# A change to a kernel

A Trainium2 kernel in raw Bass. Each change is traced through the code before it is run; then its result is given, and at the end why.

## The inputs

From the reference program:

~~~python
kernel_name = 'mk_vit_tower_d4_tok_img768_r4_55145c'
~~~

The reference program's inputs, by name, type and shape:

~~~text
x: float32 [16, 3, 128, 128]
L0_tok_weight: float32 [192, 768]
L0_tok_bias: float32 [192]
L0_attn_W_qkv: float32 [192, 576]
L0_attn_b_qkv: float32 [576]
L0_ffn_gate_w: float32 [192, 16]
L0_ffn_gate_b: float32 [16]
L0_ffn_fc1_w: float32 [16, 192, 384]
L0_ffn_fc1_b: float32 [16, 384]
L0_ffn_ln_w: float32 [16, 384]
L0_ffn_ln_b: float32 [16, 384]
L0_ffn_fc2_w: float32 [16, 384, 192]
L0_ffn_fc2_b: float32 [16, 192]
L1_attn_Wqkv_w: float32 [576, 192]
L1_attn_Wqkv_b: float32 [576]
L1_attn_Wproj_w: float32 [192, 192]
L1_attn_Wproj_b: float32 [192]
L1_ffn_Wr: float32 [16, 192]
L1_ffn_W1: float32 [16, 192, 768]
L1_ffn_b1: float32 [16, 768]
L1_ffn_W2: float32 [16, 768, 192]
L1_ffn_b2: float32 [16, 192]
L2_attn_fc1_w: float32 [96, 192]
L2_attn_fc1_b: float32 [96]
L2_attn_convA_w: float32 [64, 96]
L2_attn_convA_b: float32 [64]
L2_attn_convB_w: float32 [96, 64]
L2_attn_convB_b: float32 [96]
L2_attn_qkv_w: float32 [288, 96]
L2_attn_qkv_b: float32 [288]
L2_attn_rpb: float32 [4, 9, 9]
L2_attn_proj_w: float32 [96, 96]
L2_attn_proj_b: float32 [96]
L2_attn_fc2_w: float32 [192, 96]
L2_attn_fc2_b: float32 [192]
L2_ffn_gate_w: float32 [32, 192]
L2_ffn_W1: float32 [32, 192, 512]
L2_ffn_b1: float32 [32, 512]
L2_ffn_W2: float32 [32, 512, 512]
L2_ffn_b2: float32 [32, 512]
L2_ffn_W3: float32 [32, 512, 64]
L2_ffn_b3: float32 [32, 64]
L2_ffn_Wl: float32 [32, 64, 192]
L2_ffn_bl: float32 [32, 192]
L3_attn_norm1_w: float32 [192]
L3_attn_w_in: float32 [192, 780]
L3_attn_conv_w: float32 [384, 4]
L3_attn_w_bc: float32 [384, 96]
L3_attn_D_skip: float32 [6]
L3_attn_w_out: float32 [384, 192]
L3_attn_norm2_w: float32 [192]
L3_attn_ff_w1: float32 [192, 768]
L3_attn_ff_b1: float32 [768]
L3_attn_ff_w2: float32 [768, 192]
L3_attn_ff_b2: float32 [192]
L3_ffn_w1: float32 [512, 192, 16]
L3_ffn_w2: float32 [192, 512, 16]
~~~

## The kernel

This version passes the check below. Parts that the changes do not touch are left out, as marked.

~~~python
from contextlib import ExitStack
import concourse.bass as bass
from concourse import mybir
F32 = mybir.dt.float32
I32 = mybir.dt.int32
U32 = mybir.dt.uint32
ALU = mybir.AluOpType
ACT = mybir.ActivationFunctionType
AX_X = mybir.AxisListType.X
P = 128
D = 192
DC = 96
N_TOK = 1024
NT = N_TOK // P
# ... lines 15 to 28 left out
class Chain:
    def __init__(self, eng, sem):
        self.eng, self.sem, self.n, self.base = eng, sem, 0, 0
    def __call__(self, ins):
        ins.then_inc(self.sem, 1)
        self.n += 1
        self.eng.wait_ge(self.sem, self.base + self.n)
class Tower:
    pass
def sems(nc, ctx, prefix, *names):
    handles = [ctx.enter_context(nc.semaphore(f"{prefix}_{n}")) for n in names]
    def clear():
        for handle in handles:
            nc.gpsimd.sem_clear(handle)
    if prefix not in ("m0", "m1", "m2"):
        ctx.callback(clear)
    return handles
def wait_alone(eng, sem, value, waited):
    eng.wait_ge(sem, value)
    eng.sem_inc(waited, 1)
def tokens_stage(nc, T, patches, loads):
    with ExitStack() as ctx:
        xs = ctx.enter_context(nc.sbuf_tensor("tok_x", [P, 6, N_TOK], F32))
        s_x = sems(nc, ctx, "tok", *[f"patches{k}" for k in range(6)])
        s_mm, s_h, s_z = sems(nc, ctx, "tok", "products", "h", "zeros")
        norm = Norm(nc, T, ctx, "n0", lambda t: (t, 2 * P))
        with nc.Block() as block:
            @block.sync
            def _(sp):
                sp.dma_start(T.w["tok_w"][:, :, :], loads["tok_w"][1]).then_inc(T.loaded["tok_w"], 16)
                for k in range(1, 6, 2):
                    sp.dma_start(xs[:, k, :], patches[:, k, :]).then_inc(s_x[k], 16)
                for name, (dst, src) in loads.items():
                    if name != "tok_w":
                        sp.dma_start(dst, src).then_inc(T.loaded[name], 16)
            @block.scalar
            def _(act):
# ... lines 66 to 68 left out
                for name in ("tok_b", "consts", "a0_w"):
                    act.wait_ge(T.loaded[name], 16)
                for slots in (T.slots_x, T.slots_y):
                    act.dma_start(slots.rearrange("(n p) d -> p n d", p=P),
                                  T.zeros[:, :].unsqueeze(1).to_broadcast([P, slots.shape[0] // P, D])
# ... lines 74 to 80 left out
            def _(pe):
                pe.wait_ge(T.loaded["tok_w"], 16)
                for k in range(6):
                    pe.wait_ge(s_x[k], 16)
                    for t in range(NT):
                        mm = pe.matmul(T.ps[:, t, 0:D], xs[:, k, t * P:(t + 1) * P], T.w["tok_w"][:, k, :],
                                       start=(k == 0), stop=(k == 5))
                        if k == 5:
                            mm.then_inc(s_mm, 1)
# ... lines 90 to 95 stand in the diff
                dve.memset(T.ones[:, :], 1.0)
                dve.memset(T.power[:, :], -0.5)
                norm.eng = dve
                dve.memset(T.xT[DC:DC + 1, 0, :], 1.0)
                dve.memset(T.aT[DC:DC + 1, 0, :], 1.0)
                dve.wait_ge(T.loaded["tok_b"], 16)
                for t in range(NT):
                    dve.wait_ge(s_mm, t + 1)
                    dve.tensor_tensor(T.h[:, t, :], T.ps[:, t, 0:D], T.w["tok_b"][:, :], ALU.add).then_inc(s_h, 1)
                    dve.wait_ge(s_h, t + 1)
# ... lines 106 to 113 stand in the diff
        self.s_st, self.s_mv, self.s_var, self.s_rstd, self.s_xn, self.s_tp, self.s_cp = sems(
            nc, ctx, name, "stats", "moments", "variance", "rstd", "xn", "transposed", "copied")
        if rms_weight is not None:
            self.ms, self.rrms, self.xr = sb("ms", [P, NT]), sb("rrms", [P, NT]), sb("xr", [P, NT, D])
# ... lines 118 to 141 stand in the diff
        if self.weight is not None:
            dve.scalar_tensor_tensor(self.ms[:, t:t + 1], self.rstd[:, t:t + 1], self.rstd[:, t:t + 1],
                                     self.mv[:, t, 1:2], ALU.mult, ALU.mult).then_inc(self.s_sq, 1)
        dve.tensor_scalar(T.xn[:, t, :], T.h[:, t, :], self.mv[:, t, 0:1], self.rstd[:, t:t + 1],
                          ALU.subtract, ALU.mult).then_inc(self.s_xn, 1)
        if self.weight is not None:
            dve.wait_ge(self.s_sq, t + 1)
            dve.tensor_scalar(self.ms[:, t:t + 1], self.ms[:, t:t + 1], 1e-6, None, ALU.add).then_inc(self.s_ms, 1)
    def _scale(self, t):
        self.eng.wait_ge(self.s_xn, t + 1)
        self.eng.wait_ge(self.s_rrms, t + 1)
        self.eng.tensor_scalar(self.xr[:, t, :], self.T.xn[:, t, :], self.rrms[:, t:t + 1], None,
                               ALU.mult).then_inc(self.s_xr, 1)
# ... lines 155 to 158 left out
    def pool_rms(self, pool, t):
        power = self.T.power[:, 0:1]
        if self.weight is not None:
            pool.wait_ge(self.s_ms, t + 1)
            pool.tensor_tensor(self.rrms[:, t:t + 1], self.ms[:, t:t + 1], power, ALU.pow).then_inc(self.s_rrms, 1)
    def pe(self, pe, t):
        T, (bank, col) = self.T, self.place(t)
        pe.wait_ge(self.s_xn if self.weight is None else self.s_xr, t + 1)
        if t >= self.reuse:
            pe.wait_ge(self.s_cp, t - self.reuse + 1)
        src = T.xn if self.weight is None else self.xr
# ... lines 170 to 175 stand in the diff
            act.wait_ge(T.loaded["a3_norm1"], 16)
            act.wait_ge(T.loaded["a3_norm2"], 16)
        for t in range(NT):
            bank, col = self.place(t)
            act.wait_ge(self.s_tp, t + 1)
            if self.weight is None:
                act.activation(T.xT[0:DC, :, t * P:(t + 1) * P],
                               T.ps[0:DC, bank, col:col + 2 * P].rearrange("p (c n) -> p c n", c=2),
                               ACT.Copy).then_inc(self.s_cp, 1)
                continue
            act.activation(T.xT[0:DC, 0, t * P:(t + 1) * P], T.ps[0:DC, bank, col:col + P], ACT.Copy,
                           scale=self.weight[:, 0:1])
# ... lines 188 to 196 stand in the diff
                norm.eng = dve
                for t in range(NT):
                    norm.dve(t)
                norm.dve_end()
            @block.gpsimd
            def _(pool):
                for t in range(NT):
                    norm.pool(pool, t)
                    norm.pool_rms(pool, t)
            @block.scalar
            def _(act):
                norm.act(act)
            @block.tensor
# ... lines 210 to 215 stand in the diff
        sb = lambda n, s: ctx.enter_context(nc.sbuf_tensor(f"a0_{n}", s, F32))
        qk = sb("qk", [DC, 4, N_TOK])
        v = sb("v", [P, NT, D])
        logit = sb("logit", [P, NT, P])
# ... lines 220 to 222 left out
        total = sb("total", [P, NT])
        inv = sb("inv", [P, NT])
# ... lines 225 to 231 stand in the diff
                pe.wait_ge(T.loaded["a0_w"], 16)
                for o in range(4):
                    for half in range(2):
                        cols = slice(half * HALF, (half + 1) * HALF)
                        pe.matmul(T.ps[0:DC, 2 * o + half, :], T.w["a0_w"][:, 0, o * DC:(o + 1) * DC],
                                  T.xT[:, 0, cols], start=True, stop=False)
                        pe.matmul(T.ps[0:DC, 2 * o + half, :], T.w["a0_w"][0:DC, 1, o * DC:(o + 1) * DC],
                                  T.xT[0:DC, 1, cols], start=False, stop=True).then_inc(s_qkmm, 1)
                for t in range(NT):
                    pe.wait_ge(s_qk, t + 1)
                    pe.matmul(T.ps[:, t, 0:D], T.xT[:, 0, t * P:(t + 1) * P], T.w["a0_w"][:, 0, 2 * D:3 * D],
                              start=True, stop=False)
                    pe.matmul(T.ps[:, t, 0:D], T.xT[0:DC, 1, t * P:(t + 1) * P], T.w["a0_w"][0:DC, 1, 2 * D:3 * D],
# ... lines 245 to 251 left out
                for t in range(NT):
                    pe.wait_ge(s_e, t + 1)
                    pe.transpose(T.ps[:, t, P:2 * P], prob[:, t, :], T.ident).then_inc(s_t, 1)
                for t in range(NT):
                    pe.wait_ge(s_pT, t + 1)
                    pe.matmul(T.ps[:, t, 2 * P:2 * P + D], probT[:, t, :], v[:, t, :],
# ... lines 258 to 263 stand in the diff
                    norm.pool(pool, t)
            @block.scalar
            def _(act):
# ... lines 267 to 270 left out
                for t in range(NT):
                    act.wait_ge(s_l, t + 1)
                    act.activation(prob[:, t, :], logit[:, t, :], ACT.Exp, bias=top[:, t:t + 1],
                                   accum_out=total[:, t:t + 1]).then_inc(s_e, 1)
# ... lines 275 to 279 left out
            def _(dve):
                chain = Chain(dve, s_c)
                norm.eng = dve
# ... lines 283 to 285 left out
                for t in range(NT):
                    dve.wait_ge(s_smm, t + 1)
                    chain(dve.scalar_tensor_tensor(logit[:, t, :], T.ps[:, t, 0:P], scale, T.block_mask,
                                                   ALU.mult, ALU.add))
                    dve.tensor_reduce(top[:, t:t + 1], logit[:, t, :], AX_X, ALU.max,
                                      negate=True).then_inc(s_l, 1)
                dve.wait_ge(s_e, NT)
# ... lines 293 to 300 left out
def windowed_attention(nc, T, name, scores, scale, bias, heads, width, v, first_key_tile, ctxs):
    blocks = 12 // heads
    W = 384
    with ExitStack() as ctx:
        sb = lambda n, s: ctx.enter_context(nc.sbuf_tensor(f"{name}_{n}", s, F32))
        logit = sb("logit", [P, 2, 4, W])
        shifted = sb("shifted", [P, 2, 4 * W])
# ... lines 308 to 311 left out
        s_c, s_s, s_l, s_m, s_sh, s_e, s_t, s_pT, s_o, s_a = sems(
            nc, ctx, name, "chain", "scores", "logits", "maxima", "shifted", "exps", "transposed", "probT",
            "products", "contexts")
        with nc.Block() as block:
            @block.tensor
            def _(pe):
# ... lines 318 to 324 left out
                def turn(t):
                    pe.wait_ge(s_e, t + 1)
# ... lines 327 to 355 left out
            def _(dve):
# ... lines 357 to 364 left out
                for t in range(NT):
                    dve.wait_ge(s_s, t + 1)
                    if t >= 2:
                        dve.wait_ge(s_sh, t - 1)
# ... lines 369 to 380 left out
            def _(pool):
                for t in range(NT):
                    pool.wait_ge(s_m, t + 1)
                    if t >= 2:
                        pool.wait_ge(s_e, t - 1)
                    pool.tensor_tensor(shifted[:, t % 2, :].rearrange("p (h k) -> p h k", h=heads),
# ... lines 387 to 389 left out
                                       ALU.subtract).then_inc(s_sh, 1)
            @block.scalar
            def _(act):
                def exps(t):
                    act.wait_ge(s_sh, t + 1)
                    if t >= 2:
                        act.wait_ge(s_t, 3 * (t - 1))
                    act.activation(prob[:, t % 2, :, :].rearrange("p b k -> p (b k)"), shifted[:, t % 2, :],
                                   ACT.Exp).then_inc(s_e, 1)
# ... lines 399 to 408 left out
def attention1_stage(nc, T):
    H, W = 12, 16
    with ExitStack() as ctx:
# ... lines 412 to 416 left out
        s_qmm, s_q, s_vmm, s_v, s_one, s_qh = sems(nc, ctx, "a1p", "q_products", "q", "v_products", "v", "ones",
                                                   "q_heads")
        with nc.Block() as block:
            @block.tensor
            def _(pe):
                pe.wait_ge(T.loaded["a1_w"], 16)
                pe.wait_ge(T.loaded["a1_proj"], 16)
                for c in range(2):
                    for half in range(2):
# ... lines 426 to 428 left out
                        pe.matmul(T.ps[0:DC, 2 * c + half, :], T.w["a1_w"][0:DC, 1, c * DC:(c + 1) * DC],
                                  T.xT[0:DC, 1, cols], start=False, stop=True).then_inc(s_qmm, 1)
                for t in range(NT):
                    if t >= 4:
                        pe.wait_ge(s_v, t - 3)
                    pe.matmul(T.ps[:, 4 + t % 4, 0:D], T.xT[:, 0, t * P:(t + 1) * P], T.w["a1_w"][:, 0, :],
                              start=True, stop=False)
                    pe.matmul(T.ps[:, 4 + t % 4, 0:D], T.xT[0:DC, 1, t * P:(t + 1) * P], T.w["a1_w"][0:DC, 1, :],
# ... lines 437 to 460 left out
            return qT[:, c, t * P:(t + 1) * P], q_head[:, c, j:j + 3, t * P:(t + 1) * P]
        windowed_attention(nc, T, "a1", scores, float(W) ** -0.5,
# ... lines 463 to 469 stand in the diff
                for t in range(NT):
# ... lines 471 to 473 left out
                for t in range(NT):
# ... lines 475 to 477 left out
                    pe.matmul(T.ps[:, t, 2 * P:2 * P + D], T.aT[0:DC, 1, t * P:(t + 1) * P],
# ... lines 479 to 484 stand in the diff
                    norm.pool(pool, t)
# ... lines 486 to 494 left out
            def _(dve):
                norm.eng = dve
                for t in range(NT):
                    dve.wait_ge(s_mm, t + 1)
# ... lines 499 to 502 left out
                norm.dve_end()
def attention2_stage(nc, T, a):
    H, W, M = 4, 24, 64
    first_key_tile = lambda t: min(max(t - 1, 0), NT - 3)
    kind = lambda t: 0 if t == 0 else 2 if t == NT - 1 else 1
    with ExitStack() as ctx:
# ... lines 509 to 519 left out
        s_b, s_f, s_xs, s_am, s_a, s_bm, s_p, s_g, s_qm, s_q, s_km, s_k, s_vm, s_v, s_one = sems(
            nc, ctx, "a2p", "bias", "fc1_products", "fc1", "convA_products", "convA", "convB_products",
            "pre", "gelu", "q_products", "q", "k_products", "k_heads", "v_products", "v", "ones")
        with nc.Block() as block:
# ... lines 524 to 528 left out
            def _(pe):
                for n in ("a2_fc1", "a2_convA", "a2_convB", "a2_qkv", "a2_proj", "a2_fc2", "a2_cols"):
                    pe.wait_ge(T.loaded[n], 16)
# ... lines 532 to 594 left out
            return qT[:, t * P:(t + 1) * P], k_head[:, g, k0:k0 + 384]
        windowed_attention(nc, T, "a2", scores, float(W) ** -0.5, lambda t: bias[:, kind(t), :, :],
# ... lines 597 to 603 stand in the diff
                for t in range(NT):
                    mm = pe.transpose(T.ps[0:DC, t // 4, (t % 4) * P:(t % 4 + 1) * P], ctxs[:, t, :], T.ident)
# ... lines 606 to 611 left out
                for t in range(NT):
# ... lines 613 to 615 left out
                    pe.matmul(T.ps[:, 4 + t % 4, 0:D], gT[:, t * P:(t + 1) * P], T.w["a2_fc2"][:, :],
                              start=True, stop=True).then_inc(s_mm, 1)
                    if t >= 4:
# ... lines 619 to 624 stand in the diff
                    norm.pool(pool, t)
            @block.scalar
# ... lines 627 to 636 left out
            def _(dve):
                dve.tensor_tensor(T.h[:, :, :], T.h[:, :, :], T.xn[:, :, :], ALU.add).then_inc(s_hx, 1)
                dve.wait_ge(s_hx, 1)
                norm.eng = dve
                for t in range(NT):
                    dve.wait_ge(s_mm, t + 1)
                    dve.tensor_tensor(T.h[:, t, :], T.ps[:, 4 + t % 4, 0:D], T.h[:, t, :],
                                      ALU.add).then_inc(s_h, 1)
                    dve.wait_ge(s_h, t + 1)
# ... lines 646 to 652 stand in the diff
        most = (N_TOK * self.C + experts * (P - 1)) // P
        self.tiles = -(-most // 4) * 4
class ExpertWeights:
    def __init__(self, nc, ctx, m, arrays):
        self.m, self.arrays = m, arrays
        self.bufs = [ctx.enter_context(nc.sbuf_tensor(f"{m.name}e_w{n}", [w.shape[1], U, w.shape[2]], F32))
                     for n, w in enumerate(arrays)]
        self.s_in = [sems(nc, ctx, f"{m.name}e_w{n}", *[f"in{u}" for u in range(U)]) for n in range(len(arrays))]
    def load(self, sp, n, tile, u, s_used=None, times=None):
        expert = sp.value_load(self.m.expert_of[0:1, tile], min_val=0, max_val=self.m.E - 1)
        if s_used is not None:
            sp.wait_ge(s_used, times)
        sp.dma_start(self.bufs[n][:, u, :], self.arrays[n][bass.ds(expert, 1), :, :].rearrange("a p n -> p (a n)")
                     ).then_inc(self.s_in[n][u], 16)
    def load_first(self, sp):
# ... lines 668 to 674 stand in the diff
        sb = lambda n, s, dt=F32: ctx.enter_context(nc.sbuf_tensor(f"{name}r_{n}", s, dt))
        logit = sb("logit", [P, NT, E])
        prob = sb("prob", [P, NT, E])
# ... lines 678 to 681 left out
        pick = sb("pick", [P, C, NT, E])
        taken = sb("taken", [P, NT, E])
        totals = sb("totals", [P, NT, E])
        before = sb("before", [P, NT + 1, E])
        n_tiles = sb("n_tiles", [P, E])
        more = sb("more", [P, E, NT])
        ends = sb("ends", [P, E])
        zeros = sb("zeros", [P, E])
        start = sb("start", [P, E])
        slot = sb("slot", [P, NT, E])
        slot_of = sb("slot_of", [P, C, NT, E])
        slot_f = sb("slot_f", [P, C, NT])
# ... lines 694 to 715 stand in the diff
                both = taken[:, :, :].rearrange("p t e -> p (t e)")
                pe.matmul(T.ps[:, 1, 0:NT * E], T.consts[:, C_LT:C_LT + P], both, start=True, stop=True)
                pe.matmul(T.ps[:, 2, 0:NT * E], T.ones[:, :], both, start=True, stop=True).then_inc(s_rk, 1)
                if meanwhile:
                    meanwhile["pe"](pe)
            @block.scalar
            def _(act):
                act.wait_ge(s_sh, 1)
                act.activation(prob[:, :, :], logit[:, :, :], ACT.Exp).then_inc(s_e, 1)
                if meanwhile:
                    meanwhile["act"](act)
            @block.sync
            def _(sp):
                if meanwhile:
                    meanwhile["sync"](sp)
                sp.wait_ge(s_map, 1)
                weights.load_first(sp)
# ... lines 733 to 740 stand in the diff
                dve.tensor_tensor(logit[:, :, :], logit[:, :, :], over_experts(small[:, 0, :]),
                                  ALU.subtract).then_inc(s_sh, 1)
                dve.wait_ge(s_e, 1)
# ... lines 744 to 758 left out
                if m.renormalise:
# ... lines 760 to 764 left out
                chain(dve.tensor_tensor(taken[:, :, :], pick[:, 0, :, :], pick[:, 1, :, :], ALU.add))
                for k in range(2, C):
                    chain(dve.tensor_tensor(taken[:, :, :], taken[:, :, :], pick[:, k, :, :], ALU.add))
                dve.sem_inc(s_tk, 1)
                dve.wait_ge(s_rk, 1)
# ... lines 770 to 789 left out
                dve.tensor_copy(m.slots[:, :, :], slot_f[:, :, :]).then_inc(s_sl, 1)
# ... lines 791 to 799 left out
                dve.tensor_copy(m.expert_of[:, :], map_f[:, :]).then_inc(s_map, 1)
# ... lines 801 to 811 left out
            def _(pool):
                pool.wait_ge(s_sl, 1)
                pool.wait_ge(T.s_cleared, 32)
                for t in range(NT):
                    for k in range(C):
                        pool.indirect_dma_start(
                            T.slots_x, bass.IndirectOffsetOnAxis(m.slots[:, k, t:t + 1], 0),
                            T.xn[:, t, :], None).then_inc(m.s_scattered, 16)
                pool.wait_ge(m.s_scattered, 16 * NT * C)
def combine_stage(nc, T, m, norm_name, plus_x, bias=None, rms_weight=None):
    E = m.E
    with ExitStack() as ctx:
        y = ctx.enter_context(nc.sbuf_tensor(f"{m.name}c_y", [P, NT, m.C, D], F32))
        s_c, s_h = sems(nc, ctx, f"{m.name}c", "chain", "h")
        norm = Norm(nc, T, ctx, norm_name, lambda t: (2 + t % 2, 0), reuse=2, rms_weight=rms_weight)
        if bias is not None:
            b = ctx.enter_context(nc.sbuf_tensor(f"{m.name}c_b", [E, D], F32))
            gatesT = ctx.enter_context(nc.sbuf_tensor(f"{m.name}c_gatesT", [E, N_TOK], F32))
            s_b, s_tp, s_gT, s_bm = sems(nc, ctx, f"{m.name}b", "bias", "transposed", "gatesT", "bias_products")
        with nc.Block() as block:
            if bias is not None:
# ... lines 833 to 836 left out
            def _(pe):
                if bias is not None:
                    for t in range(NT):
                        mm = pe.transpose(T.ps[0:E, t // 4, (t % 4) * P:(t % 4 + 1) * P], m.gates[:, t, :], T.ident)
# ... lines 841 to 843 left out
                    for t in range(NT):
                        pe.wait_ge(s_gT, t // 4 + 1)
                        if t >= 4:
                            pe.wait_ge(s_h, t - 3)
                        pe.matmul(T.ps[:, 4 + t % 4, 0:D], gatesT[:, t * P:(t + 1) * P], b[:, :],
# ... lines 849 to 854 stand in the diff
                    for i in range(2):
                        act.wait_ge(s_tp, i + 1)
                        act.activation(gatesT[:, i * HALF:(i + 1) * HALF], T.ps[0:E, i, :], ACT.Copy).then_inc(s_gT, 1)
                norm.act(act)
            @block.gpsimd
            def _(pool):
                for t in range(NT):
                    for k in range(m.C):
                        pool.indirect_dma_start(
                            y[:, t, k, :], None, T.slots_y,
                            bass.IndirectOffsetOnAxis(m.slots[:, k, t:t + 1], 0)).then_inc(m.s_gathered[t], 16)
# ... lines 866 to 875 left out
            def _(dve):
                chain = Chain(dve, s_c)
                if plus_x:
                    chain(dve.tensor_tensor(T.h[:, :, :], T.h[:, :, :], T.xn[:, :, :], ALU.add))
                norm.eng = dve
                if bias is not None:
# ... lines 882 to 893 left out
U = 4
LAG = 2
def pipelined(eng, m, steps, at_end=None):
# ... lines 897 to 916 left out
class Loop:
    def __init__(self, i, first):
        self.i, self.first = i, first
    def after(self, u, times=1, back=0):
        return self.i * (U * times) + (u + 1 - back) * times
def expert_loop(nc, T, m, weights, layers):
    name = m.name
    with ExitStack() as ctx:
# ... lines 925 to 928 left out
        s_x = sems(nc, ctx, f"{name}e", *[f"x{u}" for u in range(U)])
        s_out = m.s_stored
        s_tp, s_xs, s_1, s_ymm, s_y, s_one = sems(
# ... lines 932 to 991 left out
def moe1(nc, T, a):
    m = T.m1
    F, FC = 768, 6
    def layers(S):
        xsT, (w1, w2) = S["xsT"], S["bufs"]
        h1 = S["ctx"].enter_context(nc.sbuf_tensor("m1_h1", [P, U, F], F32))
        s_1, s_g = S["s_1"], sems(nc, S["ctx"], "m1x", "gelu")[0]
# ... lines 999 to 1029 left out
        return {"pe": [(1, layer1), (0, S["turn_x"]), (2, layer2)], "act": [(1, gelu)],
                "dve": [(0, S["copy_x"]), (2, S["copy_y"])], "pool": [(2, S["store_y"])],
# ... lines 1032 to 1038 stand in the diff
    m = T.m2
    F, FC, B = 512, 4, 64
    W3 = FC * F
    B2 = W3 + FC * B
    def layers(S):
        xsT, (w1, w23, wl) = S["xsT"], S["bufs"]
        sb = lambda n, s: S["ctx"].enter_context(nc.sbuf_tensor(f"m2_{n}", s, F32))
        h1, h2, z = sb("h1", [P, U, F]), sb("h2", [P, U, F]), sb("z", [B + 1, U, P])
        s_1 = S["s_1"]
        s_g1, s_2, s_g2, s_3, s_z, s_one = sems(nc, S["ctx"], "m2x", "gelu1", "layer2", "gelu2",
# ... lines 1049 to 1102 left out
        return {"pe": [(2, layer2), (1, layer1), (0, S["turn_x"]), (2, layer34)],
                "act": [(2, gelu2), (1, gelu1)],
                "dve": [(0, S["copy_x"]), (2, add_b3), (2, S["copy_y"])],
# ... lines 1106 to 1112 stand in the diff
    sb = lambda n, s: ctx.enter_context(nc.sbuf_tensor(f"sh_{n}", s, F32))
    w1, w2 = sb("w1", [DC + 1, 2 * F]), sb("w2", [P, e_w2.shape[2]])
    g, hT = sb("g", [P, NT, F]), sb("hT", [P, 2, F])
    stats, mv, var, root, rstd = sb("stats", [P, NT, 6]), sb("mv", [P, NT, 2]), sb("var", [P, NT]), \
        sb("root", [P, NT]), sb("rstd", [P, NT])
    s_w1, s_w2, s_1, s_g, s_c, s_var, s_root, s_n, s_t, s_hT, s_2, s_h = sems(
# ... lines 1119 to 1123 left out
    def layer1(pe):
        pe.wait_ge(s_w1, 16)
        for t in range(NT):
# ... lines 1127 to 1129 left out
            pe.matmul(out, T.xT[:, 0, t * P:(t + 1) * P], w1[:, 0:F], start=True, stop=False)
            pe.matmul(out, T.xT[0:DC, 1, t * P:(t + 1) * P], w1[0:DC, F:2 * F], start=False, stop=True
# ... lines 1132 to 1167 left out
        chain = Chain(dve, s_c)
# ... lines 1169 to 1186 left out
def moe0(nc, T, a):
# ... lines 1188 to 1191 left out
    def layers(S):
        xsT, (w1, w2) = S["xsT"], S["bufs"]
        sb = lambda n, s: S["ctx"].enter_context(nc.sbuf_tensor(f"m0_{n}", s, F32))
        g, gn, hT = sb("g", [P, U, F]), sb("gn", [P, U, F]), sb("hT", [P, U, F])
        stats, mv, rstd, power = sb("stats", [P, U, 6]), sb("mv", [P, U, 2]), sb("rstd", [P, U]), sb("power", [P, 1])
        s_1 = S["s_1"]
        s_g, s_st, s_mv, s_var, s_r, s_n, s_t, s_hT, s_pw, s_waited = sems(
# ... lines 1199 to 1236 left out
        def moments(dve, at, tiles):
            for u in tiles:
                dve.wait_ge(s_g, at.after(u))
                dve.bn_stats(stats[:, u, :], g[:, u, :]).then_inc(s_st, 1)
            for u in tiles:
                wait_alone(dve, s_st, at.after(u), s_waited)
                dve.bn_aggr(mv[:, u, :], stats[:, u, :]).then_inc(s_mv, 1)
# ... lines 1244 to 1260 left out
                "dve": [(1, moments), (0, S["copy_x"]), (1, normalise), (2, S["copy_y"])],
                "pool": [(1, inverse_root), (2, S["store_y"])], "dve_first": dve_first}
# ... lines 1263 to 1269 stand in the diff
def rms_stage(nc, T, name, weight):
    with ExitStack() as ctx:
# ... lines 1272 to 1274 left out
        s_c, s_sq, s_ms, s_r, s_xr, s_tp, s_cp = sems(nc, ctx, name, "chain", "squares", "mean_square", "rstd",
                                                      "xr", "transposed", "copied")
        with nc.Block() as block:
# ... lines 1278 to 1289 left out
            def _(dve):
                chain = Chain(dve, s_c)
                chain(dve.memset(power[:, :], -0.5))
                dve.wait_ge(s_sq, NT)
                dve.wait_ge(T.loaded["a3_norm1"], 16)
                dve.wait_ge(T.loaded["a3_norm2"], 16)
                dve.tensor_scalar(ms[:, :], ms[:, :], 1.0 / D, 1e-6, ALU.mult, ALU.add).then_inc(s_ms, 1)
                dve.wait_ge(s_r, 1)
                for t in range(NT):
                    dve.tensor_scalar(xr[:, t, :], T.xn[:, t, :], rstd[:, t:t + 1], None,
                                      ALU.mult).then_inc(s_xr, 1)
                for t in range(NT):
                    dve.wait_ge(s_tp, t + 1)
                    for c in range(2):
                        dve.tensor_scalar(T.xT[0:DC, c, t * P:(t + 1) * P], T.ps[0:DC, t, c * P:(c + 1) * P],
                                          weight[:, c:c + 1], None, ALU.mult).then_inc(s_cp, 1)
                dve.wait_ge(s_cp, 2 * NT)
            @block.tensor
            def _(pe):
                for t in range(NT):
                    pe.wait_ge(s_xr, t + 1)
# ... lines 1311 to 1313 left out
def mixer_stage(nc, T, a):
    H, HD, DI, NS = 6, 64, 384, 8
    LANES = H * 16
    with ExitStack() as ctx:
# ... lines 1318 to 1326 left out
        with ExitStack() as inner:
# ... lines 1328 to 1343 left out
            (s_c, s_vm, s_vp, s_pm, s_par, s_pd, s_gm, s_g, s_tap, s_cm, s_v, s_bm, s_bcc, s_n, s_r, s_bn, s_tp,
             s_ev, s_zero, s_um, s_u, s_in, s_ab, s_e, s_l, s_part, s_G, s_blank, s_root, s_x) = sems(
# ... lines 1346 to 1349 left out
            s_gd = sems(nc, inner, "a3o", *[f"response_out{k}" for k in range(PARTS)])
            s_rd = sems(nc, inner, "a3i", *[f"response_in{k}" for k in range(PARTS)])
            with nc.Block() as block:
                @block.tensor
                def _(pe):
                    pe.wait_ge(T.loaded["a3_in"], 16)
# ... lines 1356 to 1376 left out
                    pe.wait_ge(T.loaded["a3_bc"], 16)
# ... lines 1378 to 1408 left out
                def _(act):
# ... lines 1410 to 1420 left out
                    act.activation(e1[:, :], pd[:, :], ACT.Exp, scale=-1.0).then_inc(s_e, 1)
                    act.activation(t0[:, :], pa[:, :], ACT.Abs).then_inc(s_ab, 1)
                    act.wait_ge(s_ab, 1)
                    act.activation(e0[:, :], t0[:, :], ACT.Exp, scale=-1.0).then_inc(s_e, 1)
                    act.wait_ge(s_e, 2)
# ... lines 1426 to 1475 left out
                def _(pool):
                    pool.wait_ge(T.loaded["a3_conv"], 16)
# ... lines 1478 to 1501 left out
                def _(dve):
# ... lines 1503 to 1507 left out
                    dve.wait_ge(s_e, 1)
# ... lines 1509 to 1543 left out
        with ExitStack() as inner:
# ... lines 1545 to 1549 left out
            s_c, s_b, s_m, s_y, s_sk, s_gt, s_t, s_gT, s_o, s_x = sems(
                nc, inner, "a3y", "chain", "bc_products", "mix", "y_products", "skip", "gated", "transposed",
                "gatedT", "products", "x")
            with nc.Block() as block:
                @block.tensor
                def _(pe):
# ... lines 1556 to 1562 left out
                    pe.wait_ge(T.loaded["a3_out"], 16)
# ... lines 1564 to 1599 left out
                def _(pool):
                    pool.wait_ge(T.loaded["a3_skip"], 16)
# ... lines 1602 to 1640 left out
    with ExitStack() as ctx:
        f1 = ctx.enter_context(nc.sbuf_tensor("a3f_f1", [P, 6, N_TOK], F32))
        s_f, s_g, s_o, s_hx, s_h = sems(nc, ctx, "a3f", "ff1", "gelu", "ff2", "h_x", "h")
        norm = Norm(nc, T, ctx, "n7", lambda t: (t % 4, 0), reuse=4)
        with nc.Block() as block:
            @block.tensor
            def _(pe):
                pe.wait_ge(T.loaded["a3_ff1"], 16)
                pe.wait_ge(T.loaded["a3_ff2"], 16)
                for n in range(12):
# ... lines 1651 to 1654 left out
                    pe.matmul(T.ps[:, n % 4, :], T.w["a3_ff1"][:, 0, j * P:(j + 1) * P], T.xT[:, 0, cols],
                              start=True, stop=False)
                    pe.matmul(T.ps[:, n % 4, :], T.w["a3_ff1"][0:DC, 1, j * P:(j + 1) * P], T.xT[0:DC, 1, cols],
                              start=False, stop=True).then_inc(s_f, 1)
                pe.wait_ge(s_g, 12)
                for t in range(NT):
                    if t >= 4:
                        pe.wait_ge(s_h, t - 3)
                    for j in range(6):
# ... lines 1664 to 1673 stand in the diff
                    norm.pool(pool, t)
            @block.scalar
# ... lines 1676 to 1682 left out
            def _(dve):
                dve.wait_ge(T.loaded["a3_b2"], 16)
# ... lines 1685 to 1689 left out
                norm.eng = dve
# ... lines 1691 to 1695 left out
                norm.dve_end()
KNOTS, GRID = 16, 13.0 / 8.0
def kan_layer(nc, T, name, x, rounds, centres, weights, columns, products, finish):
# ... lines 1699 to 1702 left out
    with ExitStack() as ctx:
# ... lines 1704 to 1709 left out
        s_w = sems(nc, ctx, name, *[f"w{u}" for u in range(U_)])
        s_v, s_near, s_cut, s_sq, s_cube, s_basis, s_used, s_pool, s_waited = sems(
# ... lines 1712 to 1808 left out
def kan_stages(nc, T, a):
    HID, HC = 512, 4
    with ExitStack() as ctx:
        sb = lambda n, s: ctx.enter_context(nc.sbuf_tensor(f"kan_{n}", s, F32))
        hid = sb("hid", [P, HC, N_TOK])
        with ExitStack() as inner:
            x2 = inner.enter_context(nc.sbuf_tensor("kan_x2", [P, 3, N_TOK], F32))
            xd = inner.enter_context(nc.sbuf_tensor("kan_xd", [P, NT, 3, 2, 64], F32))
            s_d, s_tp, s_cp = sems(nc, inner, "kan0", "doubled", "transposed", "copied")
            with nc.Block() as block:
# ... lines 1819 to 1832 left out
                def _(act):
                    for t in range(NT):
                        act.wait_ge(s_tp, t + 1)
                        act.activation(x2[:, :, t * P:(t + 1) * P],
                                       T.ps[:, t, 0:3 * P].rearrange("p (c n) -> p c n", c=3),
                                       ACT.Copy).then_inc(s_cp, 1)
                    act.wait_ge(s_cp, NT)
# ... lines 1840 to 1845 left out
            def finish1():
                s_h, = sems(nc, inner, "kan1f", "hidden")
# ... lines 1848 to 1864 left out
        def finish2():
            s_h, = sems(nc, ctx, "kan2f", "h")
# ... lines 1867 to 1873 left out
def tower(nc, a, out):
    with ExitStack() as ctx:
        T = Tower()
        T.w = {}
        sb = lambda n, s, dt=F32: ctx.enter_context(nc.sbuf_tensor(n, s, dt))
        consts = sb("consts", [P, C_N])
        T.consts = consts
        T.ident = consts[:, C_ID:C_ID + P]
        T.block_mask = consts[:, C_BLK:C_BLK + P]
        T.causal3 = consts[:, C_CAU:C_CAU + 3 * P]
        T.h = sb("h", [P, NT, D])
        T.xn = sb("xn", [P, NT, D])
        T.xT = sb("xT", [DC + 1, 2, N_TOK])
        T.aT = sb("aT", [DC + 1, 2, N_TOK])
        T.ones = sb("ones", [P, P])
        T.zeros = sb("zeros", [P, D])
        T.power = sb("power", [P, NT])
        T.ps = ctx.enter_context(nc.psum_tensor("ps", [P, 8, HALF], F32))
        loads = {}
        for name in WEIGHTS:
# ... lines 1894 to 1897 left out
            loads[name] = (full, src)
            if name == "tok_b":
# ... lines 1900 to 1906 stand in the diff
        for m in (T.m0, T.m1, T.m2):
            m.s_scattered, = sems(nc, ctx, m.name, "scattered")
            m.s_gathered = sems(nc, ctx, m.name, *[f"gathered{t}" for t in range(NT)])
            m.s_stored = sems(nc, ctx, m.name, *[f"stored{u}" for u in range(U)])
            if m.biased:
                m.gates = sb(f"{m.name}_gates", [P, NT, m.E])
            m.gate = sb(f"{m.name}_gate", [P, m.C, NT])
            m.slots = sb(f"{m.name}_slots", [P, m.C, NT], U32)
# ... lines 1915 to 1928 left out
        s_out, = sems(nc, ctx, "end", "stored")
        with nc.Block() as block:
            @block.sync
            def _(sp):
# ... lines 1933 to 1935 left out
                for loaded in T.loaded.values():
                    sp.wait_ge(loaded, 16)
# ... lines 1938 to 2058 left out
~~~

## The check

Each version is built for the chip and then run in the instruction-level simulator with its race detector on. The run must end, and the outputs must be finite and agree with the reference within bounds. A version can fail by a data race, a semaphore race, a deadlock, NaN or inf, wrong values, a read of memory that it has not written, or a refusal by the build. The simulator fills memory that was never written with NaN and refuses most reads of bytes that still belong to an earlier tile.

## Change 1, to the kernel above

~~~diff
--- before.py
+++ after.py
@@ -90,6 +90,7 @@
                 pe.wait_ge(T.loaded["consts"], 16)
                 for t in range(NT):
                     norm.pe(pe, t)
+                norm.pe_end(pe)
             @block.vector
             def _(dve):
                 dve.memset(T.zeros[:, :], 0.0).then_inc(s_z, 1)
@@ -106,8 +107,8 @@
                     norm.dve(t)
                 norm.dve_end()
 class Norm:
-    def __init__(self, nc, T, ctx, name, place, reuse=NT, rms_weight=None):
-        self.T, self.place, self.reuse, self.weight = T, place, reuse, rms_weight
+    def __init__(self, nc, T, ctx, name, place, reuse=NT, rms_weight=None, route=None):
+        self.T, self.place, self.reuse, self.weight, self.route = T, place, reuse, rms_weight, route
         sb = lambda n, s: ctx.enter_context(nc.sbuf_tensor(f"{name}_{n}", s, F32))
         self.stats, self.mv, self.var, self.rstd = sb("stats", [P, NT, 6]), sb("mv", [P, NT, 2]), sb("var", [P, NT]), \
             sb("rstd", [P, NT])
@@ -118,24 +119,27 @@
             self.s_sq, self.s_ms, self.s_rrms, self.s_xr = sems(
                 nc, ctx, name, "squares", "mean_square", "rrms", "xr")
     def dve(self, t):
-        T = self.T
-        self.eng.bn_stats(self.stats[:, t, :], T.h[:, t, :]).then_inc(self.s_st, 1)
-        if t >= 2:
-            self._normalise(t - 2)
-        if self.weight is not None and t >= 4:
-            self._scale(t - 4)
+        self.eng.bn_stats(self.stats[:, t, :], self.T.h[:, t, :]).then_inc(self.s_st, 1)
+        if t >= 1:
+            self._moments(t - 1)
+        if t >= 3:
+            self._normalise(t - 3)
+        if self.weight is not None and t >= 5:
+            self._scale(t - 5)
+    def dve_end(self):
+        self._moments(NT - 1)
+        for t in range(NT - 3, NT):
+            self._normalise(t)
+        if self.weight is not None:
+            for t in range(NT - 5, NT):
+                self._scale(t)
+            self.eng.wait_ge(self.s_xr, NT)
+        self.eng.wait_ge(self.s_xn, NT)
+    def _moments(self, t):
         self.eng.wait_ge(self.s_st, t + 1)
         self.eng.bn_aggr(self.mv[:, t, :], self.stats[:, t, :]).then_inc(self.s_mv, 1)
         self.eng.wait_ge(self.s_mv, t + 1)
         self.eng.tensor_scalar(self.var[:, t:t + 1], self.mv[:, t, 1:2], 1e-5, None, ALU.add).then_inc(self.s_var, 1)
-    def dve_end(self):
-        for t in (NT - 2, NT - 1):
-            self._normalise(t)
-        if self.weight is not None:
-            for t in range(NT - 4, NT):
-                self._scale(t)
-            self.eng.wait_ge(self.s_xr, NT)
-        self.eng.wait_ge(self.s_xn, NT)
     def _normalise(self, t):
         T, dve = self.T, self.eng
         dve.wait_ge(self.s_rstd, t + 1)
@@ -170,6 +174,20 @@
         for c in range(2):
             mm = pe.transpose(T.ps[0:DC, bank, col + c * P:col + (c + 1) * P], src[:, t, c * DC:(c + 1) * DC], T.ident)
         mm.then_inc(self.s_tp, 1)
+        if self.route and t >= 2:
+            self._logits(pe, t - 2)
+    def pe_end(self, pe):
+        if self.route:
+            self._logits(pe, NT - 2)
+            self._logits(pe, NT - 1)
+    def _logits(self, pe, t):
+        T, m = self.T, self.route
+        if t == 0:
+            pe.wait_ge(T.loaded[m.gate_w], 16)
+        pe.wait_ge(self.s_cp, t + 1)
+        w, out = T.w[m.gate_w], T.ps[:, m.logit_bank, t * m.E:(t + 1) * m.E]
+        pe.matmul(out, T.xT[:, 0, t * P:(t + 1) * P], w[:, 0, :], start=True, stop=False)
+        pe.matmul(out, T.xT[0:DC, 1, t * P:(t + 1) * P], w[0:DC, 1, :], start=False, stop=True)
     def act(self, act):
         T = self.T
         if self.weight is not None:
@@ -188,9 +206,9 @@
             act.activation(T.xT[0:DC, 1, t * P:(t + 1) * P], T.ps[0:DC, bank, col + P:col + 2 * P], ACT.Copy,
                            scale=self.weight[:, 1:2]).then_inc(self.s_cp, 1)
         act.wait_ge(self.s_cp, NT)
-def norm_stage(nc, T, name, rms_weight=None):
+def norm_stage(nc, T, name, rms_weight=None, route=None):
     with ExitStack() as ctx:
-        norm = Norm(nc, T, ctx, name, lambda t: (t, 0), rms_weight=rms_weight)
+        norm = Norm(nc, T, ctx, name, lambda t: (4 + t % 4, 0), reuse=4, rms_weight=rms_weight, route=route)
         with nc.Block() as block:
             @block.vector
             def _(dve):
@@ -210,6 +228,7 @@
             def _(pe):
                 for t in range(NT):
                     norm.pe(pe, t)
+                norm.pe_end(pe)
 def attention0_stage(nc, T):
     scale = float(D) ** -0.5
     with ExitStack() as ctx:
@@ -225,7 +244,7 @@
         s_c, s_qkmm, s_qk, s_vmm, s_v, s_smm, s_l, s_e, s_t, s_pT, s_o, s_h = sems(
             nc, ctx, "a0", "chain", "qk_products", "qk", "v_products", "v", "scores", "logits", "exps",
             "transposed", "probT", "contexts", "h")
-        norm = Norm(nc, T, ctx, "n1", lambda t: (t, 0))
+        norm = Norm(nc, T, ctx, "n1", lambda t: (t, 0), route=T.m0)
         with nc.Block() as block:
             @block.tensor
             def _(pe):
@@ -258,6 +277,7 @@
                               start=True, stop=True).then_inc(s_o, 1)
                 for t in range(NT):
                     norm.pe(pe, t)
+                norm.pe_end(pe)
             @block.gpsimd
             def _(pool):
                 for t in range(NT):
@@ -463,7 +483,7 @@
                            lambda t: T.causal3.unsqueeze(1).to_broadcast([P, 4, 384]),
                            H, W, v, lambda t: t, ctxs)
         s_tp, s_aT, s_mm, s_h = sems(nc, ctx, "a1o", "transposed", "aT", "products", "h")
-        norm = Norm(nc, T, ctx, "n3", lambda t: (t, 0))
+        norm = Norm(nc, T, ctx, "n3", lambda t: (t, 0), route=T.m1)
         with nc.Block() as block:
             @block.tensor
             def _(pe):
@@ -479,6 +499,7 @@
                               T.w["a1_proj"][0:DC, 1, :], start=False, stop=True).then_inc(s_mm, 1)
                 for t in range(NT):
                     norm.pe(pe, t)
+                norm.pe_end(pe)
             @block.gpsimd
             def _(pool):
                 for t in range(NT):
@@ -597,7 +618,7 @@
                            H, W, v, first_key_tile, ctxs)
         s_tp, s_cT, s_pm, s_pT, s_mm, s_hx, s_h = sems(nc, ctx, "a2o", "transposed", "ctxT", "proj_products",
                                                        "proj", "products", "h_x", "h")
-        norm = Norm(nc, T, ctx, "n5", lambda t: (t % 4, 0), reuse=4)
+        norm = Norm(nc, T, ctx, "n5", lambda t: (t % 3, 0), reuse=3, route=T.m2)
         with nc.Block() as block:
             @block.tensor
             def _(pe):
@@ -619,6 +640,7 @@
                         norm.pe(pe, t - 4)
                 for t in range(NT - 4, NT):
                     norm.pe(pe, t)
+                norm.pe_end(pe)
             @block.gpsimd
             def _(pool):
                 for t in range(NT):
@@ -646,7 +668,8 @@
                     norm.dve(t)
                 norm.dve_end()
 class Moe:
-    def __init__(self, name, experts, picks, shared=False, renormalise=False, biased=True):
+    def __init__(self, name, gate_w, experts, picks, logit_bank=0, shared=False, renormalise=False, biased=True):
+        self.gate_w, self.logit_bank = gate_w, logit_bank
         self.name, self.E, self.K, self.shared, self.renormalise = name, experts, picks, shared, renormalise
         self.biased = biased
         self.C = picks
@@ -668,7 +691,7 @@
         for u in range(U):
             for n in range(len(self.arrays)):
                 self.load(sp, n, slice(u, u + 1), u)
-def route_stage(nc, T, m, gate_w, weights, meanwhile=None):
+def route_stage(nc, T, m, weights, meanwhile=None):
     meanwhile = meanwhile or {}
     E, K, C, name = m.E, m.K, m.C, m.name
     with ExitStack() as ctx:
@@ -694,22 +717,14 @@
         past = sb("past", [1, m.tiles, E])
         map_f = sb("map_f", [1, m.tiles + 1])
         round_used = sb("round_used", [1, m.tiles // U])
-        s_c, s_mm, s_sh, s_e, s_tk, s_rk, s_sl, s_map = sems(
-            nc, ctx, f"{name}r", "chain", "logits", "shifted", "exps", "taken", "ranks", "slots", "experts")
+        s_c, s_sh, s_e, s_tk, s_rk, s_sl, s_map = sems(
+            nc, ctx, f"{name}r", "chain", "shifted", "exps", "taken", "ranks", "slots", "experts")
         iota = T.consts[:, C_IOTA:C_IOTA + E]
         over_tiles = lambda x: x.unsqueeze(1).to_broadcast([P, NT, E])
         over_experts = lambda x: x.unsqueeze(2).to_broadcast([P, NT, E])
         with nc.Block() as block:
             @block.tensor
             def _(pe):
-                pe.wait_ge(T.loaded[gate_w], 16)
-                w = T.w[gate_w]
-                for t in range(NT):
-                    pe.matmul(T.ps[:, 0, t * E:(t + 1) * E], T.xT[:, 0, t * P:(t + 1) * P], w[:, 0, :],
-                              start=True, stop=False)
-                    mm = pe.matmul(T.ps[:, 0, t * E:(t + 1) * E], T.xT[0:DC, 1, t * P:(t + 1) * P],
-                                   w[0:DC, 1, :], start=False, stop=True)
-                mm.then_inc(s_mm, 1)
                 if meanwhile:
                     meanwhile["pe_first"](pe)
                 pe.wait_ge(s_tk, 1)
@@ -733,8 +748,7 @@
             @block.vector
             def _(dve):
                 chain = Chain(dve, s_c)
-                dve.wait_ge(s_mm, 1)
-                chain(dve.tensor_copy(logit[:, :, :], T.ps[:, 0, 0:NT * E].rearrange("p (t e) -> p t e", e=E)))
+                chain(dve.tensor_copy(logit[:, :, :], T.ps[:, m.logit_bank, 0:NT * E].rearrange("p (t e) -> p t e", e=E)))
                 if m.shared:
                     chain(dve.memset(logit[:, :, 0:1], -1.0e9))
                 chain(dve.tensor_reduce(small[:, 0, :], logit[:, :, :], AX_X, ALU.max))
@@ -849,6 +863,7 @@
                                   start=True, stop=True).then_inc(s_bm, 1)
                 for t in range(NT):
                     norm.pe(pe, t)
+                norm.pe_end(pe)
             @block.scalar
             def _(act):
                 if bias is not None:
@@ -1032,7 +1047,7 @@
                 "dve_first": lambda dve: None}
     with ExitStack() as ctx:
         weights = ExpertWeights(nc, ctx, m, [a["e1_w1"], a["e1_w2"]])
-        route_stage(nc, T, m, "e1_gate", weights)
+        route_stage(nc, T, m, weights)
         expert_loop(nc, T, m, weights, layers)
     combine_stage(nc, T, m, "n4", plus_x=True, bias=a["e1_w1"][:, DC, F:F + D])
 def moe2(nc, T, a):
@@ -1106,7 +1121,7 @@
                 "pool": [(2, S["store_y"])], "dve_first": dve_first}
     with ExitStack() as ctx:
         weights = ExpertWeights(nc, ctx, m, [a["e2_w1"], a["e2_w23"], a["e2_wl"]])
-        route_stage(nc, T, m, "e2_gate", weights)
+        route_stage(nc, T, m, weights)
         expert_loop(nc, T, m, weights, layers)
     combine_stage(nc, T, m, "n6", plus_x=False, rms_weight=T.w["a3_norm1"])
 def shared_expert(nc, T, ctx, e_w1, e_w2, F, FC, LNW, LNB):
@@ -1263,7 +1278,7 @@
     with ExitStack() as ctx:
         weights = ExpertWeights(nc, ctx, m, [a["e0_w1"], a["e0_w2"]])
         with ExitStack() as inner:
-            route_stage(nc, T, m, "e0_gate", weights,
+            route_stage(nc, T, m, weights,
                         shared_expert(nc, T, inner, a["e0_w1"], a["e0_w2"], F, FC, LNW, LNB))
         expert_loop(nc, T, m, weights, layers)
     combine_stage(nc, T, m, "n2", plus_x=False, bias=a["e0_w1"][:, DC, F:F + D])
@@ -1664,10 +1679,11 @@
                         mm = pe.matmul(T.ps[:, 4 + t % 4, 0:D], f1[:, j, t * P:(t + 1) * P], T.w["a3_ff2"][:, j, :],
                                        start=(j == 0), stop=(j == 5))
                     mm.then_inc(s_o, 1)
-                    if t >= 2:
-                        norm.pe(pe, t - 2)
-                for t in range(NT - 2, NT):
+                    if t >= 4:
+                        norm.pe(pe, t - 4)
+                for t in range(NT - 4, NT):
                     norm.pe(pe, t)
+                norm.pe_end(pe)
             @block.gpsimd
             def _(pool):
                 for t in range(NT):
@@ -1900,7 +1916,8 @@
                 loads["consts"] = (consts[:, :], a["consts"])
         T.loaded = {n: ctx.enter_context(nc.semaphore(f"in_{n}")) for n in loads}
         T.s_cleared = ctx.enter_context(nc.semaphore("cleared"))
-        T.m0, T.m1, T.m2 = Moe("m0", 16, 3, shared=True), Moe("m1", 16, 2), Moe("m2", 32, 2, renormalise=True, biased=False)
+        T.m0, T.m1, T.m2 = Moe("m0", "e0_gate", 16, 3, shared=True), Moe("m1", "e1_gate", 16, 2), \
+            Moe("m2", "e2_gate", 32, 2, logit_bank=3, renormalise=True, biased=False)
         slots = max(m.tiles for m in (T.m0, T.m1, T.m2)) * P
         T.slots_x = nc.dram_tensor("slots_x_out", (slots, D), F32, kind="Internal").ap()
         T.slots_y = nc.dram_tensor("slots_y_out", (slots, D), F32, kind="Internal").ap()
~~~

### Trace

1. Hunks in order.
- tokens_stage: `norm.pe_end(pe)`, route None.
- Norm: a `route` field. `dve(t)` becomes stats(t), moments(t-1), normalise(t-3), scale(t-5), with matching tails in `dve_end`.
- Norm.pe, `pe_end`, `_logits`: gate matmuls on PE, two tiles behind the transposes, into `T.ps[:, logit_bank, t*E:(t+1)*E]`, waiting on `s_cp`.
- norm_stage: banks 4 to 7, reuse 4.
- n1 and n3: route m0 and m1, logits in bank 0. n5: banks 0 to 2, reuse 3, route m2, logits in bank 3.
- Moe: `gate_w`, `logit_bank`. route_stage: gate matmuls, `s_mm` and its wait removed; the copy reads `logit_bank`.
- combine_stage: `pe_end`. moe0, moe1, moe2: the argument is dropped.
- a3 feed-forward: `norm.pe` lag 2 becomes 4.
- tower: new Moe arguments.

2. Norm.dve by hand. dve(0): stats(0). dve(1): stats(1), moments(0). dve(3): stats(3), moments(2), normalise(0). dve(5): stats(5), moments(4), normalise(2), scale(0). dve(7): stats(7), moments(6), normalise(4), scale(2). The tail does moments(7), normalise 5 to 7, scale 3 to 7. Each index occurs once, in ascending order, so every count matches `t + 1`.

3. Can `wait_ge(self.s_st, t + 1)` be met by the wrong increment, now that stats(t+1) is issued ahead of it? All increments of `s_st` come from VectorE, whose queue the Trainium skill's PSUM page calls strict FIFO, and stats(t) is the (t+1)-th of them. The page on VectorE warns that its pipeline flush does not make a same-engine read-after-write safe; here the semaphore wait stands before `bn_aggr`, and `s_mv` before the read of `mv[:, t, 1:2]`. `_normalise` comes after `s_rstd`, which Pool raises after `var`. Closed.

4. Do DVE and Pool block each other? For the RMS form as norm_stage has it, Pool does pool(t), then pool_rms(t), which waits `s_ms >= t+1`. That comes from normalise(t) inside dve(t+3), whose only Pool need is `s_rstd >= t+1`, already raised. Then pool(t+1) raises what dve(t+4) needs. scale(t-5) in dve(t) needs pool_rms(t-5), which follows normalise(t-5) of dve(t-2). No cycle. Tail: normalise(7) needs pool(7), which needs moments(7), the first call of `dve_end`. In order.

5. Does the longer DVE lag stall PE where norm.pe is interleaved with products? In a3f at t=4, PE issues product 4 after `s_h >= 1`, then norm.pe(0) needs `s_xn >= 1`. That comes in dve(3), which needs only the fourth product, already issued. With the old lag 2, norm.pe(0) at t=2 would have waited on a later product; `if t >= 4` removes that. At t=7, norm.pe(3) needs normalise(3) in dve(6), the seventh product, issued. The tail takes 4 to 7. a2 already used lag 4. The printed loops of a0, a1, combine and tokens put `norm.pe` after their products. Closed.

6. `_logits` schedule: pe(2) gives logits 0, pe(7) gives logits 5, `pe_end` gives 6 and 7. logits(0) waits `s_cp >= 1`, from ACT after transpose 0; logits(7) waits `s_cp >= 8`, after the last transpose was issued. ACT waits only on `s_tp`, so no cycle. In a2 the reuse wait for t=3 is `s_cp >= 1`, for t=7 `s_cp >= 5`; both come from tiles already transposed.

7. Operands. `xT[:, 0, ...]` has 97 partitions, `w[:, 0, :]` the same slice as the removed code; the second pair uses 0:DC. Who wrote the bytes? ACT wrote rows 0 to 95 of tile t, covered by `s_cp >= t+1`; row 96 is the memset in tokens_stage. The gate weight is covered by `pe.wait_ge(T.loaded[m.gate_w], 16)` at t=0, and tokens_stage queues every load with no wait between them.

8. Does bank 0 collide in n1 and n3? Transposes occupy bank t, columns 0 to 255; logits use bank 0, columns 0 to 127. Only tile 0's transpose shares that bank, and ACT has read it when `s_cp >= 1`. Tile 0's attention product at columns 256 up was consumed before the norm of tile 0 could be formed. Later ACT reads are banks 1 to 7. The start flag clears the bits of bank 0, but each start/stop pair is adjacent and no other group is open there. Finished logits keep their data, because the PSUM page says the flag clears bits and not data.

9. Bank 3 in a2: transposes use t%3, so 0, 1, 2, 0, 1, 2, 0, 1, and products use 4 to 7. Logits take 8*32 = 256 columns of bank 3, under 512. Lines 606 to 615 hide which banks the projection used. The first logits come at t=6, after products of both halves of gT were issued; the old norm.pe(3) wrote bank 3 at t=7, only one trip later. logits(0) also follows `s_cp >= 1`. The printed code gives no overlap.

10. After the norm, does anything overwrite the logits before the copy? In route_stage the rank matmuls use banks 1 and 2, and only after `s_tk`, which follows the copy through `chain`. For m0, `pe_first` uses an `out` whose bank is not printed; it could already run beside the copy of bank 0 before the change.

11. The removed `dve.wait_ge(s_mm, 1)`: what orders logits(7) before `tensor_copy(logit, T.ps[:, m.logit_bank, ...])`? `_logits` has no `then_inc`. The writer is in the attention stage's Block and the reader in route_stage's Block, so the order rests on the Block boundary. `clear` issues `sem_clear` from gpsimd right after a Block, which needs a barrier of all engines there. Does that barrier wait for PE to finish or only to dispatch? The PSUM page warns that a sequencer increment is no completion signal, while an increment on a drain is. The all-engine barrier is described as drain plus wait across five engines. Closing waits such as `act.wait_ge(self.s_cp, NT)` show a cautious style but do not prove that the boundary lacks a drain. The Block's own exit code is not printed. With a drain, logits(7) lands before DVE enters the next block; without one this is a race.

12. Other places. norm_stage: tile t goes to bank 4 + t%4, and the reuse wait `s_cp >= t-3` covers both ACT copies because the increment sits on the second one. combine_stage and a3f have route None, so `pe_end` is empty. Moe's positional arguments line up: name, gate, experts, picks. `T.m0` is created in tower while it sets up the semaphores and slots.

13. Weighing. Lags, banks, counts and operands close on printed lines. The riskiest access is the unguarded read of `logit_bank` by DVE; it is closed by the Block boundary between the stages, provided that barrier drains PE. If it does not, the failure would be a data race on PSUM. The forecast is a pass, with that race as the main alternative.

Verdict before the run: it passes the check (chance of passing: 68 in 100).

### Result

The version passed the check.

## Why change 1 passed

A near version deadlocked:

~~~text
DeadlockException: Deadlock detected!
simulate(): machine quiescent with 66 timeline(s) still parked — deadlock:
  core 0 I-10028: parked on SemWait { wait: SyncWait { sync_type: semaphore, id: 97, ant_name: Some("barrier_Pool_Activation_PE_DVE_SP_release"), wait_mode: sem_ge_imm, wait_value: Some(1), wait_reg: None }, receive_overhead_ns: 0 }
  core 0 I-9807: parked on SemWait { wait: SyncWait { sync_type: semaphore, id: 244, ant_name: Some("n7_xn"), wait_mode: sem_ge_imm, wait_value: Some(1), wait_reg: None }, receive_overhead_ns: 29 }
[cut]
~~~

From that version to this one:

~~~diff
--- before.py
+++ after.py
@@ -1680,7 +1680,7 @@
                                        start=(j == 0), stop=(j == 5))
                     mm.then_inc(s_o, 1)
-                    if t >= 2:
-                        norm.pe(pe, t - 2)
-                for t in range(NT - 2, NT):
+                    if t >= 4:
+                        norm.pe(pe, t - 4)
+                for t in range(NT - 4, NT):
                     norm.pe(pe, t)
                 norm.pe_end(pe)
~~~

The riskiest place was the a3 feed-forward, where PE mixes products with `norm.pe`. The new `dve(t)` calls `self._normalise(t - 3)`, one tile later than before, so normalise(0) runs in dve(3). That needs the fourth product.

With lag 2, PE issues product 2 at t=2 and then enters norm.pe(0), waiting for `s_xn` to reach 1. Product 3 stands behind that wait, so dve(3) is never reached. The near version's message shows exactly this: a wait on `n7_xn` for value 1, with another queue parked at a five-engine barrier; the rest of the message is cut. The DVE loop there is left out; it is likely the per-tile form printed for a2.

`norm.pe(pe, t - 4)` under `if t >= 4` keeps it right: before norm.pe(0), products 0 to 4 are issued, and dve(3) needs only products 0 to 3. In the kernel before the change, normalise(0) ran in dve(2), needing products 0 to 2, all issued by t=2.

The rule comes from the code: PE's lag may not be below the DVE lag. Lag 3 would satisfy it by the same count; not run.

The logits pass from `_logits` to the DVE copy without a semaphore of their own. The boundary between the Blocks orders them; its code is not printed, and the run reported no race there.

On a chip. No chip run of this version is shown, and a pass in the simulator leaves that open.

The trace in hindsight. The forecast was right. Step 5 decided it: it counted that norm.pe(0) needs the fourth product, and that the old lag 2 would have waited on a later one, which the near version's run confirms.



Step 11 rested on the unprinted Block exit, and left open whether the barrier drains PE; the pass settles that for the simulator only. Step 9 rested partly on left-out a2 lines, and step 10 on the unprinted bank of `out`; the run reported no conflict in either. Step 5 also took the a3f DVE loop, left out, to be per tile. So step 13 claims too much where it says that lags and banks close on printed lines. The race that step 13 kept as the alternative was not reported for the passing version.

To carry over. When a software pipeline on one engine is deepened by a tile, recount every loop on another engine that interleaves producing for it with waiting on it: the items issued before the wait must include the last one the delayed step needs.
